# A change to a kernel

A Trainium2 kernel in raw Bass. Each change is traced through the code before it is run; then its result is given, and at the end why.

## The inputs

The reference program's inputs, by name, type and shape:

~~~text
x: float32 [8, 128, 256]
ctx_2048: float32 [8, 128, 256]
mask_BxSxS2_ff0: float32 [8, 128, 128]
mask_BxS2_bk0: bool [8, 128]
g_xattn: float32 [4]
g_ffn: float32 [4]
L0_xattn_ssm_kernel: float32 [16, 256]
L0_xattn_D: float32 [16]
L0_ffn_router_w: float32 [32, 256]
L0_ffn_e_bias: float32 [32]
L0_ffn_W_gate: float32 [32, 256, 128]
L0_ffn_W_up: float32 [32, 256, 128]
L0_ffn_W_down: float32 [32, 128, 256]
L0_ffn_shared_gate: float32 [256, 256]
L0_ffn_shared_up: float32 [256, 256]
L0_ffn_shared_down: float32 [256, 256]
L1_xattn_Wq: float32 [256, 256]
L1_xattn_bq: float32 [256]
L1_xattn_Wkv: float32 [256, 512]
L1_xattn_bkv: float32 [512]
L1_xattn_Wp: float32 [256, 256]
L1_xattn_bp: float32 [256]
L1_ffn_router_w: float32 [16, 256]
L1_ffn_router_bias: float32 [16]
L1_ffn_Wu: float32 [16, 256, 128]
L1_ffn_Wg: float32 [16, 256, 128]
L1_ffn_Wd: float32 [16, 128, 256]
L1_ffn_Su: float32 [1, 256, 256]
L1_ffn_Sg: float32 [1, 256, 256]
L1_ffn_Sd: float32 [1, 256, 256]
L2_xattn_Wq: float32 [256, 256]
L2_xattn_bq: float32 [256]
L2_xattn_Wk: float32 [256, 256]
L2_xattn_bk: float32 [256]
L2_xattn_Wv: float32 [256, 256]
L2_xattn_bv: float32 [256]
L2_ffn_gate_w: float32 [1024, 256]
L2_ffn_gate_b: float32 [1024]
L2_ffn_val_w: float32 [1024, 256]
L2_ffn_val_b: float32 [1024]
L2_ffn_out_w: float32 [256, 1024]
L2_ffn_out_b: float32 [256]
L3_ffn_Wg: float32 [256, 8]
L3_ffn_w1: float32 [8, 256, 1024]
L3_ffn_w2: float32 [8, 1024, 256]
~~~

## The kernel

This version passes the check below. Parts that the changes do not touch are left out, as marked.

~~~python
from contextlib import ExitStack
import concourse.bass as bass
from concourse import mybir
P = 128
NT = 8
T = P * NT
D = 256
DC = D // P
LN_EPS = 1e-5
MAGIC = 12582912.0
F32 = mybir.dt.float32
BF16 = mybir.dt.bfloat16
# ... lines 13 to 16 left out
AX = mybir.AxisListType
ARENA = 25 * 1024
LAST = 8
class Chain:
    def __init__(self, eng, sem):
        self.eng, self.sem, self.n = eng, sem, 0
    def mark(self, ins):
        self.n += 1
        return ins.then_inc(self.sem, 1)
    def wait(self):
        self.eng.wait_ge(self.sem, self.n)
    def step(self, ins):
        self.mark(ins)
        self.wait()
def build(nc, A, out):
    ctx = ExitStack()
    sems = {}
    def sem(name):
        if name not in sems:
            sems[name] = ctx.enter_context(nc.semaphore(name))
        return sems[name]
    def sb(name, shape, dt=F32):
        return ctx.enter_context(nc.sbuf_tensor(name, shape, dt))
    with ctx:
        psum = ctx.enter_context(nc.psum_tensor("psum", [P, 8 * 512], F32))
        bank = [psum[:, i * 512:(i + 1) * 512] for i in range(8)]
        x = sb("x", [P, NT, D])
        xn = sb("xn", [P, NT, D])
        xnT = sb("xnT", [P, DC, T])
        ctok = sb("ctok", [P, NT, D])
        cT = sb("cT", [P, DC, T])
        ident = sb("ident", [P, P])
        identb = sb("identb", [P, P], BF16)
# ... lines 50 to 58 left out
        arena = sb("arena", [P, ARENA])
        wring = sb("wring", [P, 10 * 1024])
        class Region:
            def __init__(self, buf, size):
                self.buf, self.at, self.size = buf, 0, size
            def f32(self, *shape):
                n = 1
                for s in shape:
                    n *= s
                v = self.buf[:, self.at:self.at + n]
                self.at += n
                assert self.at <= self.size, self.at
                return shaped(v, shape)
            def bf16(self, *shape):
                n = 1
                for s in shape:
                    n *= s
                words = (n + 1) // 2
                v = self.buf[:, self.at:self.at + words].bitcast(BF16)
                self.at += words
                assert self.at <= self.size, self.at
                return shaped(v, shape)
# ... lines 81 to 86 left out
        def bcast(ap, axis, n):
            dims = [list(d) for d in ap.ap]
            dims.insert(axis, [0, n])
            return bass.AP(tensor=ap.tensor, offset=ap.offset, ap=dims)
        def ln_vector(dve, seq, k):
            if k == 0:
                dve.wait_ge(sem("x_loaded"), 16)
            for t in range(NT):
                seq.mark(nc.vector.bn_stats(stats[:, t, :], x[:, t, :]))
            seq.wait()
            for t in range(NT):
                seq.mark(nc.vector.bn_aggr(mv[:, t, :], stats[:, t, :]))
            seq.wait()
            nc.vector.tensor_scalar(var_eps[:], mv[:, :, 1], LN_EPS, None, ALU.add).then_inc(sem("var_ready"), 1)
            dve.wait_ge(sem("std_ready"), k + 1)
            seq.step(nc.vector.reciprocal(rstd[:], std[:]))
            seq.step(nc.vector.tensor_tensor(newt[:], rstd[:], rstd[:], ALU.mult))
            seq.step(nc.vector.tensor_tensor(newt[:], newt[:], var_eps[:], ALU.mult))
            seq.step(nc.vector.tensor_scalar(newt[:], newt[:], -0.5, 1.5, ALU.mult, ALU.add))
            seq.step(nc.vector.tensor_tensor(rstd[:], rstd[:], newt[:], ALU.mult))
            for t in range(NT):
                nc.vector.tensor_scalar(xn[:, t, :], x[:, t, :], mv[:, t, 0:1], rstd[:, t:t + 1],
                                        ALU.subtract, ALU.mult).then_inc(sem("xn_ready"), 1)
        def ln_scalar(act, k):
            act.wait_ge(sem("var_ready"), k + 1)
            nc.scalar.activation(std[:], var_eps[:], ACT.Sqrt).then_inc(sem("std_ready"), 1)
            if k != 5:
                evacuate_T(act, xnT, sem("xnT_blocks"), sem("xnT_ready"), turned(k))
        def turned(k):
            return k if k < 5 else k - 1
        def evacuate_T(act, dst, blocks, ready, k):
            for half in range(2):
                for c in range(DC):
                    act.wait_ge(blocks, 4 * k + 2 * half + c + 1)
                    nc.scalar.copy(dst[:, c, half * 512:(half + 1) * 512], bank[2 * half + c][:]).then_inc(ready, 1)
        def transpose_T(pe, src, blocks, before_half=None):
# ... lines 123 to 130 left out
        def ln_tensor(pe, k):
            transpose_T(pe, xn, sem("xnT_blocks"), lambda half: pe.wait_ge(sem("xn_ready"), NT * k + 4 * (half + 1)))
# ... lines 133 to 152 left out
        def l0x_scalar(act):
# ... lines 154 to 157 left out
            evacuate_T(act, cT, sem("cT_blocks"), sem("cT_ready"), 0)
            for half in range(2):
                for c in range(DC):
                    act.wait_ge(sem("cTr_blocks"), 2 * half + c + 1)
                    nc.scalar.copy(cTr[:, c, half * 512:(half + 1) * 512], bank[4 + 2 * half + c]).then_inc(sem("cTr_ready"), 1)
            ln_scalar(act, 0)
        def l0x_gpsimd(pool):
            nc.gpsimd.memset(ident[:], 0.0).then_inc(sem("pool_consts"), 1)
            nc.gpsimd.memset(identb[:], 0.0).then_inc(sem("pool_consts"), 1)
# ... lines 167 to 179 left out
            nc.gpsimd.tensor_tensor(kpad[:, P:P + 1], kpad[:, P:P + 1], dcol[:], ALU.add).then_inc(sem("kpad_ready"), 2)
# ... lines 181 to 189 left out
        def l0x_tensor(pe):
# ... lines 191 to 199 left out
            pe.wait_ge(sem("xnT_ready"), 4)
# ... lines 201 to 217 left out
        def l0x_vector(dve, seq):
            ln_vector(dve, seq, 0)
            dve.wait_ge(sem("xnT_ready"), 4)
            for h in range(H0):
# ... lines 222 to 225 left out
                for c in range(DC):
                    q = xnT[:, c, :].rearrange("p (b s) -> p b s", b=NT)[:, :, h * HD0:(h + 1) * HD0]
                    nc.vector.tensor_tensor(prod[:, s, c, :].rearrange("p (b j i) -> p b j i", b=NT, j=HD0),
                                            bank[2 * s + c][:].rearrange("p (b j i) -> p b j i", b=NT, j=HD0),
                                            bcast(q, 2, HD0), ALU.mult).then_inc(sem("prod_ready"), 1)
                dve.wait_ge(sem("prod_ready"), DC * (h + 1))
                nc.vector.tensor_reduce(
                    z.rearrange("p c (b s) -> p (c b) s", b=NT)[:, :, h * HD0:(h + 1) * HD0],
                    prod[:, s].rearrange("p c (b j i) -> p (c b) j i", b=NT, j=HD0),
                    AX.X, ALU.add).then_inc(sem("z_ready"), 1)
# ... lines 236 to 243 left out
        class Moe:
# ... lines 245 to 274 left out
            def sem(self, what):
                return sem(f"moe_{what}")
            def wait(self, eng, what, n):
                eng.wait_ge(self.sem(what), n + self.before.get(what, 0))
# ... lines 279 to 283 left out
            def clear_rows(self, sp):
                sp.wait_ge(sem("zeros_ready"), 1)
                sp.dma_start(self.x_dram[0:self.slots, :].rearrange("(g p) d -> p g d", p=P),
                             bcast(zeros[:], 1, self.blocks)).then_inc(self.sem("cleared"), 16)
# ... lines 288 to 302 left out
            def slots_vector(self, dve, seq, ps):
# ... lines 304 to 319 left out
                nc.vector.tensor_tensor(self.idx_to[:], self.idx_f, self.spare[:], ALU.add).then_inc(self.sem("idx_ready"), 1)
# ... lines 321 to 350 left out
            def rows_scalar(self, act):
                n = 0
                for g0 in range(0, self.blocks, 4):
                    for c in range(DC):
                        self.wait(act, "rowsT_blocks", n + 1)
                        w = min(4, self.blocks - g0) * P
                        nc.scalar.copy(self.rowsT[:, c, g0 * P:g0 * P + w], bank[2 + n % 2][:, 0:w]).then_inc(self.sem("rowsT_ready"), 1)
                        n += 1
            def gather_gpsimd(self, pool):
# ... lines 360 to 362 left out
                for t in range(NT):
                    for k in range(self.K):
                        if n >= 8:
                            self.wait(pool, "added", n - 7)
# ... lines 367 to 371 left out
            def combine_vector(self, dve):
                n = 0
                for t in range(NT):
                    for k in range(self.K):
                        dve.wait_ge(sem(f"gathered{n % 8}"), 16 * (n // 8 + 1) + self.before.get("gathered", 0))
                        if k:
                            self.wait(dve, "added", n)
                        nc.vector.scalar_tensor_tensor(x[:, t, :], self.gathered[:, n % 8, :], self.kweight[:, t, k:k + 1],
                                                       x[:, t, :], ALU.mult, ALU.add).then_inc(self.sem("added"), 1)
                        n += 1
                self.wait(dve, "added", n)
        class Dense:
# ... lines 384 to 386 left out
            def sem(self, what):
                return sem(f"dense_{what}")
            def wait(self, eng, what, n):
                per_chunk = 4 if what in ("down_done", "x_added") else 2
                eng.wait_ge(self.sem(what), n + per_chunk * self.earlier)
# ... lines 392 to 430 left out
            def vector(self, dve, seq):
# ... lines 432 to 439 left out
                def down(m):
                    for v in range(4 * m, 4 * m + 4):
# ... lines 442 to 445 left out
                        if self.scale is None:
                            nc.vector.scalar_tensor_tensor(x[:, t:t + 2, :].rearrange("p a d -> p (a d)"), bank[4 + v % 4][:],
                                                           tg[:, self.gate:self.gate + 1],
                                                           x[:, t:t + 2, :].rearrange("p a d -> p (a d)"),
                                                           ALU.mult, ALU.add).then_inc(self.sem("x_added"), 1)
                        else:
                            for i in range(2):
                                ins = nc.vector.scalar_tensor_tensor(x[:, t + i, :], bank[4 + v % 4][:, i * D:(i + 1) * D],
# ... lines 454 to 465 left out
        before = sb("before", [P, P], BF16)
# ... lines 467 to 469 left out
        E0, K0, C0, NG0, TOPG = 32, 4, 40, 8, 3
        GE = E0 // NG0
        r = Region(arena, ARENA)
        moe0 = Moe("moe0", E0, K0, C0, 4, r.f32(E0 * C0 // P, D), r, 4)
# ... lines 474 to 490 left out
        RING0 = 8
# ... lines 492 to 502 left out
        def l0f_sync2(sp):
            moe0.load_rows_sync(sp)
            with sp.Fori(1, E0 // RING0) as it:
                for s in range(RING0):
                    sp.wait_ge(sem("w0_used"), (it - 1) * RING0 + s + 1)
# ... lines 508 to 514 left out
        def l0f_gpsimd2(pool):
            moe0.scatter_gpsimd(pool)
            moe0.gather_gpsimd(pool)
        def l0f_tensor(pe):
            ln_tensor(pe, 1)
            pe.wait_ge(sem("xnT_ready"), 8)
            pe.wait_ge(sem("l0f_small_loaded"), 48)
            for t in range(NT):
                for c in range(DC):
                    last = nc.tensor.matmul(bank[4][:, t * E0:(t + 1) * E0], xnT[:, c, t * P:(t + 1) * P], rw0[:, c, :],
                                            start=(c == 0), stop=(c == DC - 1))
            last.then_inc(sem("router0_done"), 1)
            moe0.positions_tensor(pe, bank[5])
            moe0.wait(pe, "idx_ready", 2)
            shared0.tensor(pe)
            moe0.rows_tensor(pe)
            with pe.Fori(0, E0 // RING0) as it:
                def up(s):
                    e = it * RING0 + s
# ... lines 534 to 536 left out
                    for j in range(2):
                        for c in range(DC):
                            last = nc.tensor.matmul(bank[s % 2][:, j * 64:j * 64 + C0], w0[:, s, (j * DC + c) * P:(j * DC + c + 1) * P],
                                                    moe0.rowsT[:, c, bass.ds(e * C0, C0)], start=(c == 0), stop=(c == DC - 1))
                    last.then_inc(sem("up0_done"), 1)
                def down(s):
                    e = it * RING0 + s
# ... lines 544 to 548 left out
                for s in range(RING0 + 1):
                    if s < RING0:
# ... lines 551 to 553 left out
                pe.wait_ge(sem("y0_ready"), it * RING0 + RING0)
        def l0f_scalar(act):
            ln_scalar(act, 1)
# ... lines 557 to 559 left out
            moe0.rows_scalar(act)
            with act.Fori(0, E0 // RING0) as it:
                for s in range(RING0 + 1):
                    e = it * RING0 + s
                    if s < RING0:
# ... lines 565 to 568 left out
                    if s:
                        act.wait_ge(sem("w0_used"), e)
                        nc.scalar.copy(y0[0:C0, bass.ds(e - 1, 1), :].rearrange("p o d -> p (o d)"), bank[2 + (s - 1) % 2][0:C0, 0:D])\
                          .then_inc(sem("y0_ready"), 1)
                act.wait_ge(sem("y0_ready"), it * RING0 + RING0)
                act.dma_start(moe0.y_dram[bass.ds(it * RING0 * C0, RING0 * C0), :].rearrange("(e c) d -> c e d", c=C0),
                              y0[0:C0, bass.ds(it * RING0, RING0), :]).then_inc(moe0.sem("y_stored"), 16)
        def l0f_vector(dve, seq):
            ln_vector(dve, seq, 1)
            dve.wait_ge(sem("scores0_ready"), 1)
            dve.wait_ge(sem("l0f_small_loaded"), 48)
            seq.mark(nc.vector.memset(gval[:, :, NG0:2 * NG0], NONE))
            seq.mark(nc.vector.memset(mval[:, :, E0:E0 + 8], NONE))
            seq.step(nc.vector.tensor_tensor(biased, scores0, bcast(ebias[:], 1, NT), ALU.add))
            m = biased.rearrange("p t (g m) -> p (t g) m", m=GE)
            hi1, lo1, hi2, lo2, top, mid, low, second = gtmp
            seq.mark(nc.vector.tensor_tensor(hi1, m[:, :, 0], m[:, :, 1], ALU.max))
            seq.mark(nc.vector.tensor_tensor(lo1, m[:, :, 0], m[:, :, 1], ALU.min))
            seq.mark(nc.vector.tensor_tensor(hi2, m[:, :, 2], m[:, :, 3], ALU.max))
            seq.step(nc.vector.tensor_tensor(lo2, m[:, :, 2], m[:, :, 3], ALU.min))
            seq.mark(nc.vector.tensor_tensor(top, hi1, hi2, ALU.max))
            seq.mark(nc.vector.tensor_tensor(mid, hi1, hi2, ALU.min))
            seq.step(nc.vector.tensor_tensor(low, lo1, lo2, ALU.max))
            seq.step(nc.vector.tensor_tensor(second, mid, low, ALU.max))
            seq.step(nc.vector.tensor_tensor(gval[:, :, 0:NG0], top.rearrange("p (t g) -> p t g", t=NT),
                                             second.rearrange("p (t g) -> p t g", t=NT), ALU.add))
            top_mask(seq, gval, gtop, grep, NG0, TOPG, gmask)
            seq.step(nc.vector.tensor_tensor(mval[:, :, 0:E0].rearrange("p t (g m) -> p t g m", m=GE),
                                             biased.rearrange("p t (g m) -> p t g m", m=GE), bcast(gmask, 3, GE), ALU.mult))
            seq.step(nc.vector.tensor_scalar(mval[:, :, 0:E0], mval[:, :, 0:E0], 0.0, None, ALU.add))
            top_mask(seq, mval, mtop, mrep, E0, K0, moe0.sel)
            nc.vector.tensor_copy(moe0.selb, moe0.sel).then_inc(moe0.sem("sel_ready"), 1)
            seq.step(nc.vector.tensor_tensor(moe0.weight, moe0.sel, scores0, ALU.mult))
            seq.step(nc.vector.tensor_reduce(wsum, moe0.weight, AX.X, ALU.add))
            seq.step(nc.vector.tensor_scalar(wsum, wsum, 1e-20, None, ALU.add))
            seq.step(nc.vector.reciprocal(wsum, wsum))
            seq.step(nc.vector.scalar_tensor_tensor(moe0.weight, moe0.weight, 2.5, bcast(wsum, 2, E0), ALU.mult, ALU.mult))
            moe0.slots_vector(dve, seq, bank[5])
            shared0.vector(dve, seq)
            with dve.Fori(0, E0 // RING0) as it:
                for s in range(RING0):
                    e = it * RING0 + s
                    dve.wait_ge(sem("silu0_done"), e + 1)
                    if s >= 2:
# ... lines 613 to 618 stand in the diff
                seq.mark(nc.vector.max(top8[:, t, :], val[:, t, 0:n]))
            seq.wait()
            seq.step(nc.vector.memset(top8[:, :, k:8], NONE))
            for t in range(NT):
                seq.mark(nc.vector.match_replace(rep[:, t, :], top8[:, t, :], val[:, t, :], TAKEN))
            seq.wait()
            seq.step(nc.vector.tensor_scalar(mask, rep[:, :, 0:n], TAKEN, None, ALU.is_equal))
        H2, HD2 = 16, 16
        ROWS = 64
        LN255 = 5.541263545158426
        wq2 = sb("wq2", [P, DC, D])
        wkv2 = sb("wkv2", [P, DC, 2 * D])
        wp2 = sb("wp2", [P, DC, D])
# ... lines 632 to 645 stand in the diff
        zs2 = r.f32(H2, NT)
# ... lines 647 to 652 stand in the diff
        tmp2 = xn[:]
        qa2 = r.bf16(NT, H2, ROWS)
# ... lines 655 to 661 stand in the diff
        rT2 = r.bf16(SLOTS2, T)
        o2 = r.f32(NT, D)
        oT2 = r.f32(DC, T)
        def bf(i):
            return bank[i].bitcast(BF16)
        GH2 = 512 // (NT * HD2)
        def l1x_sync(sp):
            for dst, src in ((wq2[:], A["l1_wq"].rearrange("(c p) n -> p c n", p=P)),
                             (wkv2[:], A["l1_wkv"].rearrange("(c p) n -> p c n", p=P)),
                             (wp2[:], A["l1_wp"].rearrange("(c p) n -> p c n", p=P)),
                             (bqk2[:, 0, :], A["l1_bq"].rearrange("(o n) -> o n", o=1).to_broadcast([P, D])),
                             (bqk2[:, 1, :], A["l1_bkv"][0:D].rearrange("(o n) -> o n", o=1).to_broadcast([P, D])),
                             (bv2[:], A["l1_bv"]),
                             (bp2[:], A["l1_bp"].rearrange("(o n) -> o n", o=1))):
                sp.dma_start(dst, src).then_inc(sem("l1x_loaded"), 16)
# ... lines 677 to 719 stand in the diff
                h, t = n // NT, n % NT
                lo = ROWS * (h % 2)
                if n >= 2:
                    pe.wait_ge(sem("e2_ready"), n - 1)
                for half in range(2):
                    last = nc.tensor.matmul(bank[2 * (n % 2) + half], qT2[lo:lo + 3 * HD2, h // 2, t * P:(t + 1) * P],
                                            kT2[lo:lo + 3 * HD2, h // 2, half * 512:(half + 1) * 512], start=True, stop=True)
                last.then_inc(sem("scores2_done"), 1)
            def turn(n):
# ... lines 729 to 731 left out
                for j in range(NT):
                    last = nc.tensor.transpose(bf(4 + n % SLOTS2)[:, j * P:(j + 1) * P], r2[:, n % SLOTS2, j * P:(j + 1) * P], identb[:])
                last.then_inc(sem("rT2_blocks"), 1)
            def values(n):
# ... lines 736 to 739 left out
                for j in range(NT):
                    last = nc.tensor.matmul(bank[7][:, (h % GH2 * NT + t) * HD2:(h % GH2 * NT + t + 1) * HD2], rT2[:, n % SLOTS2, j * P:(j + 1) * P],
                                            v2[:, j, h * HD2:(h + 1) * HD2], start=(j == 0), stop=(j == NT - 1))
                last.then_inc(sem("values2_done"), 1)
            U = H2 * NT
# ... lines 745 to 751 left out
            pe.wait_ge(sem("o2_ready"), H2 // GH2)
            pe.wait_ge(sem("ones_row_ready"), 1)
            transpose_T(pe, o2, sem("oT2_blocks"))
            pe.wait_ge(sem("oT2_ready"), 4)
            for t in range(NT):
                ps = bank[4 + t // 2][:, t % 2 * D:(t % 2 + 1) * D]
                nc.tensor.matmul(ps, ones_row[:], bp2[:], start=True, stop=False)
                for c in range(DC):
                    last = nc.tensor.matmul(ps, oT2[:, c, t * P:(t + 1) * P], wp2[:, c, :], start=False, stop=(c == DC - 1))
# ... lines 761 to 773 stand in the diff
            nc.scalar.copy(ka[:, :, 0:HD2], kd).then_inc(sem("ka2_high"), 1)
# ... lines 775 to 782 stand in the diff
                act.wait_ge(sem("bias2_ready"), n + 1)
                if n >= SLOTS2:
                    act.wait_ge(sem("r2_ready"), n - SLOTS2 + 1)
                nc.scalar.activation(e2[:, n % SLOTS2, :], psum[:, n % 2 * T:(n % 2 + 1) * T], ACT.Exp, bias=bias2[:, n:n + 1],
                                     scale=s2[:, 0, t * H2 + h:t * H2 + h + 1], accum_out=zs2[:, h, t:t + 1]).then_inc(sem("e2_ready"), 1)
            def copy_T(n):
                act.wait_ge(sem("rT2_blocks"), n + 1)
                if n >= SLOTS2:
                    act.wait_ge(sem("values2_done"), n - SLOTS2 + 1)
                nc.scalar.copy(rT2[:, n % SLOTS2, :], bf(4 + n % SLOTS2)).then_inc(sem("rT2_ready"), 1)
            U = H2 * NT
            for n in range(U + 2):
                if n < U:
                    exp(n)
                if n >= 2:
                    copy_T(n - 2)
            for half in range(2):
                for c in range(DC):
# ... lines 801 to 856 stand in the diff
            def top(n):
                h, t = n // NT, n % NT
                dve.wait_ge(sem("scores2_done"), n + 1)
                seq.step(nc.vector.tensor_reduce(nmax2[:, n:n + 1], psum[:, n % 2 * T:(n % 2 + 1) * T], AX.X, ALU.max, negate=True))
                nc.vector.tensor_scalar(bias2[:, n:n + 1], nmax2[:, n:n + 1], s2[:, 0, t * H2 + h:t * H2 + h + 1], LN255,
                                        ALU.mult, ALU.add).then_inc(sem("bias2_ready"), 1)
            def to_integers(n):
                dve.wait_ge(sem("e2_ready"), n + 1)
                if n >= SLOTS2:
                    dve.wait_ge(sem("rT2_blocks"), n - SLOTS2 + 1)
                nc.vector.tensor_scalar(r2[:, n % SLOTS2, :], e2[:, n % SLOTS2, :], MAGIC, MAGIC, ALU.add, ALU.subtract)\
                  .then_inc(sem("r2_ready"), 1)
            def scale_out(g):
                seq.step(nc.vector.reciprocal(rz2[:, g * GH2:(g + 1) * GH2, :], zs2[:, g * GH2:(g + 1) * GH2, :]))
                dve.wait_ge(sem("values2_done"), GH2 * NT * (g + 1))
                nc.vector.tensor_tensor(
                    o2.rearrange("p t (h d) -> p h t d", d=HD2)[:, g * GH2:(g + 1) * GH2],
                    bank[7].rearrange("p (h t d) -> p h t d", h=GH2, t=NT),
                    bcast(rz2[:, g * GH2:(g + 1) * GH2, :], 3, HD2), ALU.mult).then_inc(sem("o2_ready"), 1)
            dve.wait_ge(sem("qkT2_ready"), H2)
            dve.wait_ge(sem("vi2_ready"), 1)
            U = H2 * NT
# ... lines 879 to 885 left out
            scale_out(H2 // GH2 - 1)
            for b in range(4):
                dve.wait_ge(sem("proj2_done"), b + 1)
                seq.mark(nc.vector.scalar_tensor_tensor(x[:, 2 * b:2 * b + 2, :].rearrange("p a d -> p (a d)"), bank[4 + b],
                                                        tg[:, 1:2], x[:, 2 * b:2 * b + 2, :].rearrange("p a d -> p (a d)"),
                                                        ALU.mult, ALU.add))
            seq.wait()
        def small_softmax_vector(dve, seq, n, E, ps, shifted, probs, mx, total):
            dve.wait_ge(sem("router_logits"), n)
            lg = ps[:, 0:NT * E].rearrange("p (t e) -> p t e", t=NT)
            seq.step(nc.vector.tensor_reduce(mx, lg, AX.X, ALU.max))
            nc.vector.tensor_tensor(shifted, lg, bcast(mx, 2, E), ALU.subtract).then_inc(sem("router_shifted"), 1)
            dve.wait_ge(sem("router_exp"), n)
            seq.step(nc.vector.tensor_reduce(total, probs, AX.X, ALU.add))
            seq.step(nc.vector.reciprocal(total, total))
            seq.step(nc.vector.tensor_tensor(probs, probs, bcast(total, 2, E), ALU.mult))
# ... lines 902 to 904 left out
        def router_tensor(pe, E, w, ps):
            for t in range(NT):
                for c in range(DC):
                    last = nc.tensor.matmul(ps[:, t * E:(t + 1) * E], xnT[:, c, t * P:(t + 1) * P], w[:, c, :],
# ... lines 909 to 913 left out
        r = Region(arena, ARENA)
# ... lines 915 to 922 left out
        hid3 = r.f32(2, T)
        scr3 = r.f32(2, 512)
        W3 = 10 * 1024 // 768
        w3_at = [(RING0 + s) % W3 for s in range(W3)]
        def w3(m):
            a = w3_at[m % W3] * 768
            return wring[:, a:a + 768]
        def loaded3(pe, m):
            slot = w3_at[m % W3]
            pe.wait_ge(sem(f"ring_loaded{slot}"), 16 * (m // W3 + 1 + (E0 // RING0 if slot < RING0 else 0)))
        def scale3(m, t):
            return mix3[:, t, m:m + 1] if m < E3 else tg[:, 5:6]
        dense3 = Dense("dense3", N3, 5, w3, loaded3, hid3, scr3, scale=scale3, earlier=2)
        def l1f_sync(sp):
# ... lines 937 to 942 stand in the diff
                if m >= W3:
                    dense3.wait(sp, "down_done", 4 * (m - W3) + 4)
                sp.dma_start(w3(m), A["l1_experts"][m]).then_inc(sem(f"ring_loaded{w3_at[m % W3]}"), 16)
        def l1f_tensor(pe):
            ln_tensor(pe, 3)
            pe.wait_ge(sem("xnT_ready"), 16)
            pe.wait_ge(sem("l1f_small_loaded"), 32)
            router_tensor(pe, E3, rw3, bank[6])
            dense3.tensor(pe)
            if LAST >= 6:
                wsum_tensor(pe)
        def l1f_scalar(act):
            ln_scalar(act, 3)
            small_softmax_scalar(act, 1, shifted3, probs3)
            dense3.scalar(act)
            if LAST >= 6:
                wabs_scalar(act)
        def l1f_vector(dve, seq):
            ln_vector(dve, seq, 3)
            dve.wait_ge(sem("l1f_small_loaded"), 32)
            small_softmax_vector(dve, seq, 1, E3, bank[6], shifted3, probs3, mx3, total3)
            seq.mark(nc.vector.memset(val3[:, :, E3:E3 + 8], NONE))
            seq.step(nc.vector.tensor_tensor(val3[:, :, 0:E3], bank[6][:, 0:NT * E3].rearrange("p (t e) -> p t e", t=NT),
                                             bcast(rbias3[:], 1, NT), ALU.add))
            top_mask(seq, val3, top3, rep3, E3, 2, mix3)
            seq.step(nc.vector.tensor_tensor(mix3, mix3, probs3, ALU.mult))
            seq.step(nc.vector.tensor_reduce(total3, mix3, AX.X, ALU.add))
            seq.step(nc.vector.reciprocal(total3, total3))
            seq.step(nc.vector.scalar_tensor_tensor(mix3, mix3, tg[:, 5:6], bcast(total3, 2, E3), ALU.mult, ALU.mult))
            nc.vector.engine_nop().then_inc(sem("mix3_ready"), 1)
            dense3.vector(dve, seq)
            if LAST >= 6:
# ... lines 975 to 979 left out
        r = Region(arena, ARENA)
        r.at = 19 * 1024
# ... lines 982 to 987 left out
        r = Region(arena, ARENA)
        qT4 = r.f32(DC, T)
        kT4 = r.f32(DC, T)
# ... lines 991 to 998 left out
        class Attention:
            def __init__(self, name, gate, q, k, v, earlier):
                self.name, self.gate, self.q, self.k, self.v, self.earlier = name, gate, q, k, v, earlier
            def sem(self, what):
                return sem(f"attn_{what}")
            def wait(self, eng, what, n):
                per_run = NT if what in ("p_ready", "out_done") else 2
                eng.wait_ge(self.sem(what), n + per_run * self.earlier)
# ... lines 1007 to 1022 left out
            def scalar(self, act):
# ... lines 1024 to 1027 left out
                for i in range(2):
                    self.wait(act, "p_blocks", i + 1)
                    nc.scalar.copy(pT4[:, 4 * i:4 * i + 4, :].rearrange("p b q -> p (b q)"), bank[6 + i]).then_inc(self.sem("pT_ready"), 1)
            def vector(self, dve, seq, mask, offset=None, valid=None):
                for i in range(2):
                    four = slice(4 * i, 4 * i + 4)
                    self.wait(dve, "scores_done", i + 1)
                    seq.step(nc.vector.scalar_tensor_tensor(s4[:, four, :], bank[4 + i].rearrange("p (b k) -> p b k", b=4), D ** -0.5,
                                                            mask[:, four, :], ALU.mult, ALU.add if offset is None else ALU.mult))
                    if offset is not None:
                        seq.step(nc.vector.tensor_tensor(s4[:, four, :], s4[:, four, :], offset[:, four, :], ALU.add))
                    nc.vector.tensor_reduce(nmax4[:, four], s4[:, four, :], AX.X, ALU.max, negate=True).then_inc(self.sem("nmax_ready"), 1)
# ... lines 1040 to 1051 left out
        def l2x_sync(sp):
            sp.wait_ge(sem("proj2_done"), 4)
            for dst, src in ((mask4, A["mask4"].rearrange("b q k -> q b k")),
# ... lines 1055 to 1057 left out
                sp.dma_start(dst, src).then_inc(sem("l2x_loaded"), 16)
# ... lines 1059 to 1063 left out
        def l2x_tensor(pe):
            ln_tensor(pe, 4)
            pe.wait_ge(sem("xnT_ready"), 20)
# ... lines 1067 to 1088 left out
        def l2x_scalar(act):
# ... lines 1090 to 1097 left out
            for b in range(4):
                act.wait_ge(sem("v4_done"), b + 1)
                nc.scalar.copy(v4[:, 2 * b:2 * b + 2, :].rearrange("p t d -> p (t d)"), bank[b]).then_inc(sem("v4_ready"), 1)
# ... lines 1101 to 1115 left out
        r.at = 14 * 1024
# ... lines 1117 to 1123 left out
        r.at = 10 * 1024
# ... lines 1125 to 1159 left out
        def ternary_vector(dve, seq):
# ... lines 1161 to 1167 left out
            for j in range(3):
                nc.vector.tensor_scalar(w5q[:, j, :], w5[:, j, :], MAGIC, None, ALU.subtract).then_inc(sem("w5q_ready"), 1)
# ... lines 1170 to 1211 left out
        def l2f_scalar(act):
            ln_scalar(act, 5)
            for n in range(2):
                act.wait_ge(sem("xqT5_blocks"), n + 1)
                nc.scalar.copy(xqT5[:, :, n * 512:(n + 1) * 512], bf(n).rearrange("p (c t) -> p c t", c=DC)).then_inc(sem("xqT5_ready"), 1)
            for t in range(NT + 2):
# ... lines 1218 to 1220 left out
                if t >= 2:
# ... lines 1222 to 1224 left out
                    nc.scalar.copy(hqT5[:, t % 2, :], bf(4 + t % 2)).then_inc(sem("hqT5_ready"), 1)
                if 1 <= t <= NT:
# ... lines 1227 to 1229 left out
                    nc.scalar.activation(hq5[:, (t - 1) % 2, :], h5[:, (t - 1) % 2, :], ACT.Copy, bias=-MAGIC).then_inc(sem("hq5_ready"), 1)
        def gam_vector(dve, seq):
            dve.wait_ge(sem("wsum_done"), 1)
            seq.step(nc.vector.tensor_scalar(gam5[:], bank[0][:, 0:3], 1.0 / (D * HID), 1e-5, ALU.mult, ALU.max))
            nc.vector.reciprocal(igam5[:], gam5[:]).then_inc(sem("gam5_ready"), 1)
        def l2f_vector(dve, seq):
# ... lines 1236 to 1248 left out
            flat = xn[:].rearrange("p t d -> p (t d)")
            seq.step(nc.vector.tensor_scalar(flat, flat, -128.0, MAGIC, ALU.max, ALU.add))
            nc.vector.tensor_scalar(xq5.rearrange("p t d -> p (t d)"), flat, MAGIC, None, ALU.subtract).then_inc(sem("xq5_ready"), 1)
            dve.wait_ge(sem("l2f_bias_loaded"), 48)
            def linear(t, j, dst):
                dve.wait_ge(sem("up5_done"), 2 * t + j + 1)
                nc.vector.scalar_tensor_tensor(dst[:, t % 2, :], psum[:, j * HID:(j + 1) * HID], sx5[:, j, t:t + 1],
                                               bias5[:, j, :], ALU.mult, ALU.add).then_inc(sem("gv5_ready"), 1)
            def hidden(t):
# ... lines 1258 to 1267 left out
                nc.vector.tensor_scalar(h5[:, i, :], h5[:, i, :], igh5[:, i:i + 1], MAGIC, ALU.mult, ALU.add).then_inc(sem("h5_shifted"), 1)
# ... lines 1269 to 1287 left out
        def l3x_gpsimd(pool):
# ... lines 1289 to 1291 left out
            nc.gpsimd.tensor_scalar(off6, mask6, -1.0, 1e30, ALU.add, ALU.mult).then_inc(sem("mask6_steps"), 1)
        def l3x_tensor(pe):
            ln_tensor(pe, 6)
            pe.wait_ge(sem("xnT_ready"), 24)
# ... lines 1296 to 1334 left out
        def l3f_tensor(pe):
            ln_tensor(pe, 7)
            pe.wait_ge(sem("xnT_ready"), 28)
# ... lines 1338 to 1478 left out
        def _(dve):
            print("sems", len(sems))
            seq = Chain(dve, sem("vector_steps"))
# ... lines 1482 to 1496 left out
            dve.engine_nop().then_inc(sem("x_final"), 1)
# ... lines 1498 to 1545 left out
~~~

## The check

Each version is built for the chip and then run in the instruction-level simulator with its race detector on. The run must end, and the outputs must be finite and agree with the reference within bounds. A version can fail by a data race, a semaphore race, a deadlock, NaN or inf, wrong values, a read of memory that it has not written, or a refusal by the build. The simulator fills memory that was never written with NaN and refuses most reads of bytes that still belong to an earlier tile. The race detector takes semaphore waits and drains, with what follows from them, as order. Queue order serves between TensorE's matmuls and transposes, except in the row-tile case below; on another engine it does not order a compute instruction's write after an earlier compute instruction's read, whatever the distance. It also counts as data races, when nothing orders them, two engines on one PSUM bank and 32-partition quadrant, reads included; two matmuls from different row tiles of one tiling mode into one bank and quadrant; and two Pool instructions in which different Q7 cores both read or both write the same 16 partitions, the cores being counted from each operand's start partition. A wait on an engine's compute instruction covers its earlier compute instructions. Most reads of SBUF or PSUM bytes last written under another tensor's name are refused, padding included.

## Change 1, to the kernel above

~~~diff
--- before.py
+++ after.py
@@ -613,6 +613,8 @@
                         dve.wait_ge(sem("w0_used"), e - 1)
                     nc.vector.tensor_tensor(exp_h[:, s % 2, :], exp_s[:, s % 2, :], bank[s % 2][:, 64:64 + C0], ALU.mult)\
                       .then_inc(sem("h0_ready"), 1)
+            if LAST >= 3:
+                l1x_values_vector(dve, seq)
             moe0.combine_vector(dve)
         def top_mask(seq, val, top8, rep, n, k, mask):
             for t in range(NT):
@@ -632,14 +634,13 @@
         bqk2 = sb("bqk2", [P, 2, D])
         bv2 = sb("bv2", [P, DC])
         bp2 = sb("bp2", [1, D])
+        sv2 = sb("sv2", [P, DC])
+        isv2 = sb("isv2", [P, DC])
         ones_row = sb("ones_row", [1, P])
         r = Region(arena, ARENA)
         qT2 = r.bf16(H2 // 2, T)
         kT2 = r.bf16(H2 // 2, T)
         v2 = r.bf16(NT, D)
-        vT2 = r.f32(DC, T)
-        sv2 = r.f32(DC)
-        isv2 = r.f32(DC)
         am2 = r.f32(2, NT * H2)
         s2 = r.f32(2, NT * H2)
         is2 = r.f32(2, NT * H2)
@@ -647,6 +648,10 @@
         rz2 = r.f32(H2, NT)
         nmax2 = r.f32(H2 * NT)
         bias2 = r.f32(H2 * NT)
+        rv = Region(wring, 10 * 1024)
+        rv.at = RING0 * 768
+        vT2 = rv.f32(DC, T)
+        vi2 = rv.bf16(DC, T)
         overlay = r.at
         qf2 = r.f32(NT, D)
         kf2 = r.f32(NT, D)
@@ -655,7 +660,6 @@
         ka2 = r.bf16(NT, H2, ROWS)
         r = Region(arena, ARENA)
         r.at = overlay
-        vi2 = r.bf16(DC, T)
         SLOTS2 = 3
         e2 = r.f32(SLOTS2, T)
         r2 = r.bf16(SLOTS2, T)
@@ -677,43 +681,52 @@
         L1X_LOADS = 16 * 7
         def l1x_gpsimd(pool):
             nc.gpsimd.memset(ones_row[:], 1.0).then_inc(sem("ones_row_ready"), 1)
+            moe0.wait(pool, "added", NT * K0)
+            for buf in (qa2, ka2):
+                nc.gpsimd.memset(buf.rearrange("p t h r -> p (t h) r")[:, :, 3 * HD2:ROWS], 0.0).then_inc(sem("pads2_ready"), 1)
         def l1x_tensor(pe):
-            ln_tensor(pe, 2)
-            pe.wait_ge(sem("xnT_ready"), 12)
             pe.wait_ge(sem("l1x_loaded"), L1X_LOADS)
-            for j, (src, w) in enumerate(((xnT, wq2[:, :, :]), (cT, wkv2[:, :, 0:D]))):
-                for t in range(NT):
-                    for c in range(DC):
-                        last = nc.tensor.matmul(bank[4 * j + t // 2][:, t % 2 * D:(t % 2 + 1) * D], src[:, c, t * P:(t + 1) * P],
-                                                w[:, c, :], start=(c == 0), stop=(c == DC - 1))
-                    if t % 2:
-                        last.then_inc(sem("qk2_done"), 1)
-            pe.wait_ge(sem("qkf2_ready"), 4)
             for f in range(DC):
                 for half in range(2):
                     for c in range(DC):
                         last = nc.tensor.matmul(bank[2 * f + half], wkv2[:, c, D + f * P:D + (f + 1) * P],
                                                 cT[:, c, half * 512:(half + 1) * 512], start=(c == 0), stop=(c == DC - 1))
                     last.then_inc(sem("v2_done"), 1)
+            def project(first, src, w):
+                for t in range(NT):
+                    for c in range(DC):
+                        last = nc.tensor.matmul(bank[first + t // 2][:, t % 2 * D:(t % 2 + 1) * D], src[:, c, t * P:(t + 1) * P],
+                                                w[:, c, :], start=(c == 0), stop=(c == DC - 1))
+                    if t % 2:
+                        last.then_inc(sem("qk2_done"), 1)
+            project(4, cT, wkv2[:, :, 0:D])
+            pe.wait_ge(sem("vf2_ready"), 4)
+            ln_tensor(pe, 2)
+            pe.wait_ge(sem("xnT_ready"), 12)
+            project(0, xnT, wq2[:])
             for n in range(H2):
-                src = qa2 if n < H2 // 2 else ka2
+                src = ka2 if n < H2 // 2 else qa2
                 if n == 0:
-                    pe.wait_ge(sem("qkf2_ready"), 8)
-                if n % (H2 // 2) == 0:
-                    pe.wait_ge(sem("qa2_ready"), 3) if n == 0 else pe.wait_ge(sem("ka2_ready"), 4)
+                    pe.wait_ge(sem("qkf2_ready"), 4)
+                    pe.wait_ge(sem("pads2_ready"), 2)
+                    pe.wait_ge(sem("ka2_ready"), 1)
+                if n == H2 // 2:
+                    pe.wait_ge(sem("qa2_ready"), 1)
                 if n >= 4:
                     pe.wait_ge(sem("qkT2_ready"), n - 3)
                 for t in range(NT):
                     last = nc.tensor.transpose(bf(4 + n % 4)[:, t * P:(t + 1) * P],
                                                src[:, t, 2 * (n % 8):2 * (n % 8) + 2, :].rearrange("p a b -> p (a b)"), identb[:])
                 last.then_inc(sem("qkT2_blocks"), 1)
-            pe.wait_ge(sem("vi2_ready"), 1)
-            for t in range(NT):
-                for c in range(DC):
-                    last = nc.tensor.transpose(bf(t // 4)[:, (t % 4 * DC + c) * P:(t % 4 * DC + c + 1) * P],
-                                               vi2[:, c, t * P:(t + 1) * P], identb[:])
-                if t % 4 == 3:
-                    last.then_inc(sem("v2_blocks"), 1)
+                if n == H2 // 2 - 1:
+                    pe.wait_ge(sem("vi2_ready"), 1)
+                    pe.wait_ge(sem("qkf2_ready"), 8)
+                    for t in range(NT):
+                        for c in range(DC):
+                            last = nc.tensor.transpose(bf(t // 4)[:, (t % 4 * DC + c) * P:(t % 4 * DC + c + 1) * P],
+                                                       vi2[:, c, t * P:(t + 1) * P], identb[:])
+                        if t % 4 == 3:
+                            last.then_inc(sem("v2_blocks"), 1)
             pe.wait_ge(sem("v2_ready"), 2)
             pe.wait_ge(sem("qkT2_ready"), H2)
             def scores(n):
@@ -761,13 +774,13 @@
                 if t % 2:
                     last.then_inc(sem("proj2_done"), 1)
         def l1x_scalar(act):
-            ln_scalar(act, 2)
             act.wait_ge(sem("l1x_loaded"), L1X_LOADS)
             for f in range(DC):
                 for half in range(2):
                     act.wait_ge(sem("v2_done"), 2 * f + half + 1)
                     nc.scalar.activation(vT2[:, f, half * 512:(half + 1) * 512], bank[2 * f + half], ACT.Identity,
                                          bias=bv2[:, f:f + 1]).then_inc(sem("vf2_ready"), 1)
+            ln_scalar(act, 2)
             act.wait_ge(sem("kd2_ready"), 1)
             kd = kf2.rearrange("p t (h d) -> p (t h) d", h=H2)
             ka = ka2.rearrange("p t h r -> p (t h) r")
@@ -775,8 +788,13 @@
             act.wait_ge(sem("kd2_ready"), 2)
             nc.scalar.copy(ka[:, :, HD2:2 * HD2], tmp2.rearrange("p t (h d) -> p (t h) d", h=H2)).then_inc(sem("ka2_high"), 1)
             for n in range(H2):
+                if n == H2 // 2:
+                    act.wait_ge(sem("qi2_ready"), 1)
+                    qa = qa2.rearrange("p t h r -> p (t h) r")
+                    nc.scalar.copy(qa[:, :, 0:3 * HD2].rearrange("p n (a d) -> p n a d", a=3),
+                                   bcast(qf2.rearrange("p t (h d) -> p (t h) d", h=H2), 2, 3)).then_inc(sem("qa2_ready"), 1)
                 act.wait_ge(sem("qkT2_blocks"), n + 1)
-                dst = (qT2 if n < H2 // 2 else kT2)[:, n % 8, :]
+                dst = (kT2 if n < H2 // 2 else qT2)[:, n % 8, :]
                 nc.scalar.copy(dst, bf(4 + n % 4)).then_inc(sem("qkT2_ready"), 1)
             def exp(n):
                 h, t = n // NT, n % NT
@@ -801,56 +819,52 @@
                     act.wait_ge(sem("oT2_blocks"), 2 * half + c + 1)
                     nc.scalar.activation(oT2[:, c, half * 512:(half + 1) * 512], bank[2 * half + c], ACT.Copy,
                                          scale=sv2[:, c:c + 1]).then_inc(sem("oT2_ready"), 1)
+        def l1x_values_vector(dve, seq):
+            dve.wait_ge(sem("vf2_ready"), 4)
+            seq.step(nc.vector.tensor_reduce(sv2[:], vT2, AX.X, ALU.max, apply_absolute_value=True))
+            seq.step(nc.vector.tensor_scalar(sv2[:], sv2[:], 1.0 / 127.0, 1e-8, ALU.mult, ALU.max))
+            seq.step(nc.vector.reciprocal(isv2[:], sv2[:]))
+            for c in range(DC):
+                seq.mark(nc.vector.tensor_scalar(vT2[:, c, :], vT2[:, c, :], isv2[:, c:c + 1], MAGIC, ALU.mult, ALU.add))
+            seq.wait()
+            nc.vector.tensor_scalar(vi2, vT2, MAGIC, None, ALU.subtract).then_inc(sem("vi2_ready"), 1)
         def l1x_vector(dve, seq):
             ln_vector(dve, seq, 2)
             dve.wait_ge(sem("l1x_loaded"), L1X_LOADS)
-            seq.mark(nc.vector.memset(qa2, 0.0))
-            seq.mark(nc.vector.memset(ka2, 0.0))
-            for j, dst in enumerate((qf2, kf2)):
+            def take(j, dst, first, n):
                 for b in range(4):
-                    dve.wait_ge(sem("qk2_done"), 4 * j + b + 1)
-                    nc.vector.tensor_tensor(dst[:, 2 * b:2 * b + 2, :], bank[4 * j + b].rearrange("p (a d) -> p a d", a=2),
-                                            bcast(bqk2[:, j, :], 1, 2), ALU.add).then_inc(sem("qkf2_ready"), 1)
-            dve.wait_ge(sem("qkf2_ready"), 8)
-            for j, src in enumerate((qf2, kf2)):
-                seq.mark(nc.vector.tensor_reduce(am2[:, j, :], src.rearrange("p t (h d) -> p (t h) d", h=H2), AX.X, ALU.max,
-                                                 apply_absolute_value=True))
-            seq.wait()
-            for j, by in enumerate((HD2 ** -0.5 / 127.0, 1.0 / 127.0)):
-                seq.mark(nc.vector.tensor_scalar(s2[:, j, :], am2[:, j, :], by, 1e-8, ALU.mult, ALU.max))
-            seq.wait()
-            seq.step(nc.vector.reciprocal(is2[:].rearrange("p j n -> p (j n)"), s2[:].rearrange("p j n -> p (j n)")))
-            seq.step(nc.vector.tensor_scalar(is2[:, 0, :], is2[:, 0, :], HD2 ** -0.5, None, ALU.mult))
+                    dve.wait_ge(sem("qk2_done"), n + b + 1)
+                    seq.mark(nc.vector.tensor_tensor(dst[:, 2 * b:2 * b + 2, :], bank[first + b].rearrange("p (a d) -> p a d", a=2),
+                                                     bcast(bqk2[:, j, :], 1, 2), ALU.add))
+                seq.wait()
+                nc.vector.engine_nop().then_inc(sem("qkf2_ready"), 4)
             def integers(j, src):
                 v3 = src.rearrange("p t (h d) -> p (t h) d", h=H2)
                 flat = src.rearrange("p t d -> p (t d)")
+                seq.step(nc.vector.tensor_reduce(am2[:, j, :], v3, AX.X, ALU.max, apply_absolute_value=True))
+                scale = (HD2 ** -0.5, 1.0)[j]
+                seq.step(nc.vector.tensor_scalar(s2[:, j, :], am2[:, j, :], scale / 127.0, 1e-8, ALU.mult, ALU.max))
+                seq.step(nc.vector.reciprocal(is2[:, j, :], s2[:, j, :]))
+                if j == 0:
+                    seq.step(nc.vector.tensor_scalar(is2[:, 0, :], is2[:, 0, :], scale, None, ALU.mult))
                 seq.step(nc.vector.tensor_tensor(v3, v3, bcast(is2[:, j, :], 2, HD2), ALU.mult))
-                seq.step(nc.vector.tensor_scalar(flat, flat, 127.0, -127.0, ALU.min, ALU.max))
-                seq.step(nc.vector.tensor_scalar(flat, flat, MAGIC, MAGIC, ALU.add, ALU.subtract))
-            integers(0, qf2)
-            qa = qa2.rearrange("p t h r -> p (t h) r")
-            nc.vector.tensor_copy(qa[:, :, 0:3 * HD2].rearrange("p n (a d) -> p n a d", a=3),
-                                  bcast(qf2.rearrange("p t (h d) -> p (t h) d", h=H2), 2, 3)).then_inc(sem("qa2_ready"), 3)
-            integers(1, kf2)
+                return nc.vector.tensor_scalar(flat, flat, MAGIC, MAGIC, ALU.add, ALU.subtract)
+            take(1, kf2, 4, 0)
+            seq.step(integers(1, kf2))
             k3 = kf2.rearrange("p t (h d) -> p (t h) d", h=H2)
             t3 = tmp2.rearrange("p t (h d) -> p (t h) d", h=H2)
             ka = ka2.rearrange("p t h r -> p (t h) r")
             nc.vector.tensor_tensor(k3, k3, bcast(s2[:, 1, :], 2, HD2), ALU.mult).then_inc(sem("kd2_ready"), 1)
+            take(0, qf2, 0, 4)
             dve.wait_ge(sem("ka2_high"), 1)
+            dve.wait_ge(sem("kd2_ready"), 1)
+            dve.wait_ge(sem("xnT_blocks"), 12)
             nc.vector.tensor_tensor(t3, k3, ka[:, :, 0:HD2], ALU.subtract).then_inc(sem("kd2_ready"), 1)
+            q_last = integers(0, qf2)
+            q_last.then_inc(sem("qi2_ready"), 1)
             dve.wait_ge(sem("ka2_high"), 2)
             dve.wait_ge(sem("kd2_ready"), 2)
-            nc.vector.tensor_tensor(ka[:, :, 2 * HD2:3 * HD2], t3, ka[:, :, HD2:2 * HD2], ALU.subtract).then_inc(sem("ka2_ready"), 4)
-            dve.wait_ge(sem("vf2_ready"), 4)
-            seq.step(nc.vector.tensor_reduce(sv2, vT2, AX.X, ALU.max, apply_absolute_value=True))
-            seq.step(nc.vector.tensor_scalar(sv2, sv2, 1.0 / 127.0, 1e-8, ALU.mult, ALU.max))
-            seq.step(nc.vector.reciprocal(isv2, sv2))
-            for c in range(DC):
-                seq.mark(nc.vector.tensor_scalar(vT2[:, c, :], vT2[:, c, :], isv2[:, c:c + 1], 127.0, ALU.mult, ALU.min))
-            seq.wait()
-            seq.step(nc.vector.tensor_scalar(vT2, vT2, -127.0, MAGIC, ALU.max, ALU.add))
-            dve.wait_ge(sem("qa2_ready"), 3)
-            nc.vector.tensor_scalar(vi2, vT2, MAGIC, None, ALU.subtract).then_inc(sem("vi2_ready"), 1)
+            nc.vector.tensor_tensor(ka[:, :, 2 * HD2:3 * HD2], t3, ka[:, :, HD2:2 * HD2], ALU.subtract).then_inc(sem("ka2_ready"), 1)
             for b in range(2):
                 dve.wait_ge(sem("v2_blocks"), b + 1)
                 nc.vector.tensor_copy(v2[:, 4 * b:4 * b + 4, :].rearrange("p t d -> p (t d)"), bf(b)).then_inc(sem("v2_ready"), 1)
@@ -937,6 +951,7 @@
             sp.dma_start(rw3[:], A["l1_router"].rearrange("(c p) e -> p c e", p=P)).then_inc(sem("l1f_small_loaded"), 16)
             sp.dma_start(rbias3[:], A["l1_rbias"].rearrange("(o n) -> o n", o=1).to_broadcast([P, E3])).then_inc(sem("l1f_small_loaded"), 16)
         def l1f_sync2(sp):
+            sp.wait_ge(sem("v2_blocks"), 2)
             for m in range(N3):
                 if m == W3 - RING0:
                     sp.wait_ge(sem("w0_used"), E0)
~~~

### Trace

1. Hunks in order.
- `l0f_vector` gains `l1x_values_vector` before `combine_vector`.
- `sv2`, `isv2` become own tensors; `vT2`, `vi2` move to `wring` from word 6144; the arena layout shifts.
- `l1x_gpsimd` waits on `added` and clears pad columns of `qa2`, `ka2`.
- `l1x_tensor` does v first (banks 0-3), then k (banks 4-7), LN 2, q (banks 0-3). Transposes go k then q, with v transposes after n=7.
- `l1x_scalar` evacuates v before `ln_scalar`, and makes the `qa2` copy at n=8.
- `l1x_vector` is rebuilt around `take` and `integers`, and the clamps go.
- `l1f_sync2` waits for `v2_blocks` 2.

2. Space in `wring`. `rv.at = 8*768 = 6144`; `vT2` takes 2·1024 words to 8192; `vi2` takes 2048/2 = 1024 words to 9216, below 10240. `Region` asserts the same bound. The arena loses 2052 words before `overlay`, so it shrinks. The two new tensors add 8 bytes each per partition, which is small.

3. Does the ring DMA collide? `w3_at` is [8,9,10,11,12,0,...]; slot 8 begins at word 6144, exactly `vT2`. The first five loads would overwrite it, but `sp.wait_ge(sem("v2_blocks"), 2)` comes first. Both increments sit on PE transposes that read `vi2`, and PE waited `vi2_ready`, whose DVE instruction follows the DVE reads of `vT2`. The layer 0 ring occupies words 0-6143. Ordered.

4. Could that new wait hang? `v2_blocks` needs `l1x_loaded`, 112, issued by `l1x_sync`. If `l1f_sync2` stood before `l1x_sync` on sp, a cycle would form. The call order is in lines left out. For m≥13 the passing code has sp wait on dense3's `down_done`, which would already demand `l1x_sync` first, but N3 is not printed. No printed line shows a cycle. The same holds for the Pool queue: `l1x_gpsimd` must follow `gather_gpsimd`, since `added` 32 needs the gathers; that order is left out too.

5. PSUM at the start of `l1x_tensor`. v matmuls write banks 0-3. The last trip of `l0f_tensor` waits `y0_ready` 32, so ACT's reads of banks 2 and 3 are over, and its earlier reads of banks 0 and 1 with them. DVE's last `exp_h` read of bank 1 feeds the last `down`; the wait on `h0_ready` is in left-out lines, unchanged. Banks 4-7 under `project(4, ...)` were last read in `shared0.vector` and the slot work, before every h0 product on DVE. No conflict is visible.

6. Moving the values work early: is there a cycle? DVE waits `vf2_ready` 4; ACT's four evacuations need `v2_done` 1..4; PE needs `y0_ready` 32 and the loads. ACT's last y0 copy needs `w0_used` 32 from PE, which needs h0 products issued before the new call. `combine_vector` waits on gathers, and their stores were issued by ACT before v. Nothing upstream needs `added`. It advances.

7. Values chain on DVE. reduce, scale, reciprocal are `step`s; the two `vT2[:, c, :]` instructions are marked and `seq.wait()` follows before `vi2`. Removed clamp: |v|·(127/max) is at most about 127 plus rounding error, and adding MAGIC rounds that to 127. The zero case keeps the 1e-8 floor. Results are unchanged. The later ACT reader `scale=sv2[:, c:c+1]` fits the new [P, 2] tensor, written long before.

8. LN 2 on PE: banks 0-3 are rewritten by `transpose_T` after `vf2_ready` 4, so ACT has read v. ACT then evacuates xnT, PE waits `xnT_ready` 12 and `project(0, ...)` rewrites banks 0-3. `qk2_done` runs 1..4 for banks 4-7, then 5..8 for 0-3. `take(1, kf2, 4, 0)` waits 1..4; `take(0, qf2, 0, 4)` waits 5..8, first with bank 0 complete, last with bank 3. DVE and PE then work in different banks. cT was written by ACT before LN 0, and PE has since waited later ACT work.

9. `take` gathers completion with `seq.wait()` and then `engine_nop` increments `qkf2_ready` by 4. The wait precedes the nop, so 4 and 8 mean bank reads finished. PE at n=0 needs 4 before touching banks 4-7, and needs 8 before `bf(0)`, `bf(1)`. Good.

10. xn as scratch: may DVE write `t3` while PE still transposes xn? The new `dve.wait_ge(sem("xnT_blocks"), 12)` covers it: 4 blocks per LN, k=2 gives 9..12. `kd2_ready` 1 orders k3's write before the read. ACT copies tmp2 after `kd2_ready` 2; DVE touches only qf2 meanwhile, and the last subtraction waits `ka2_high` 2 and `kd2_ready` 2.

11. `integers(0, qf2)`: s2 row 0 is am·0.25/127 with the floor, and `is2` is its reciprocal times 0.25, as before. All but the last are stepped; the returned one raises `qi2_ready` to 1. ACT waits it, then copies [P,128,3,16] with a stride-0 third dim into qa columns 0-47: matching shapes, three free dims, SBUF to SBUF, legal on ACT. Clamp removal closes as in step 7.

12. Pads. Old DVE memsets cleared whole buffers; now Pool clears columns 48-63 only. Columns 0-47 of ka come from two ACT copies and the DVE subtraction, those of qa from one ACT copy. PE waits `pads2_ready` 2, `ka2_ready` 1, and `qa2_ready` 1 at n=8, so no byte is unwritten. Do the Pool writes hit live arena data? `added` 32 is DVE's last combine; DVE had waited `vf2_ready` 4 (ACT y0 work, and PE reads through `v2_done`) and every gather, hence the y stores. Both memsets start at partition 0, so each core keeps its own rows. Pool touches no PSUM.

13. Transpose loop by hand. n=0..3: k pairs into banks 4-7; n=4 waits `qkT2_ready` 1; n=7 waits 4, then v transposes. n=8 waits `qa2_ready`, which ACT reaches after blocks 1..8, all issued already; then `qkT2_ready` 5. n=15 waits 12. ACT's destination is kT2 for n<8, qT2 after, matching `src`. DVE copies `bf(0)` while PE may write bank 1: separate banks. No mutual wait.

14. Overlay reuse: e2 covers qf2 and part of kf2. ACT itself read both, and the Trainium skill does not say queue order protects ACT here. The first exp waits `bias2_ready`, after DVE waited `qkT2_ready` 16, which covers those ACT reads. r2, rT2 and o2 over kf2, qa2 and ka2 come after PE's transposes through the same chain.

15. Weighing: every printed access has a closing wait. The riskiest is the `wring` sharing, closed by `sp.wait_ge(sem("v2_blocks"), 2)`. What stays open is only left-out queue order on sp and Pool. The forecast is a pass, with a deadlock the most likely alternative.

Verdict before the run: it passes the check (chance of passing: 85 in 100).

### Result

The version passed the check.

## Why change 1 passed

A near version failed with a data race:

~~~text
RaceCondition: Single-core race (core 0)
WRITE(arena) without proper synchronization with prior op WRITE(arena) that updates gathered5 to 16, but this WRITE only waited on gathered5 >= 0. The prior op is SDMA packets on SWDGE queue 0 (qPoolDynamic) engines 0,1,2,3,4,5,6,7,8,9,10,11,12,13,14,15 (#39 on engine 0).
Prior Instruction I-443 :  PL DMACopy out=[dt.float32@arena_set+9056:[[25600, 128], [1, 256]]] in=[dt.float32@moe0_y_dram_set:[[256, 1280], [1, 256]], dt.int32@moe0_idx_from_set+5:[[32, 128], [1, 1]], R[Pool_last_index_441]] queue=qPoolDynamic mode=Copy oob_is_err=True cce_op=AluOpType.bypass single_packet=False ant_dge_precooked=False  update:S[gathered5]+=16
[cut]
~~~

From that version to this one:

~~~diff
--- before.py
+++ after.py
@@ -635,4 +635,6 @@
         bv2 = sb("bv2", [P, DC])
         bp2 = sb("bp2", [1, D])
+        sv2 = sb("sv2", [P, DC])
+        isv2 = sb("isv2", [P, DC])
         ones_row = sb("ones_row", [1, P])
         r = Region(arena, ARENA)
@@ -640,6 +642,4 @@
         kT2 = r.bf16(H2 // 2, T)
         v2 = r.bf16(NT, D)
-        sv2 = r.f32(DC)
-        isv2 = r.f32(DC)
         am2 = r.f32(2, NT * H2)
         s2 = r.f32(2, NT * H2)
@@ -822,7 +822,7 @@
         def l1x_values_vector(dve, seq):
             dve.wait_ge(sem("vf2_ready"), 4)
-            seq.step(nc.vector.tensor_reduce(sv2, vT2, AX.X, ALU.max, apply_absolute_value=True))
-            seq.step(nc.vector.tensor_scalar(sv2, sv2, 1.0 / 127.0, 1e-8, ALU.mult, ALU.max))
-            seq.step(nc.vector.reciprocal(isv2, sv2))
+            seq.step(nc.vector.tensor_reduce(sv2[:], vT2, AX.X, ALU.max, apply_absolute_value=True))
+            seq.step(nc.vector.tensor_scalar(sv2[:], sv2[:], 1.0 / 127.0, 1e-8, ALU.mult, ALU.max))
+            seq.step(nc.vector.reciprocal(isv2[:], sv2[:]))
             for c in range(DC):
                 seq.mark(nc.vector.tensor_scalar(vT2[:, c, :], vT2[:, c, :], isv2[:, c:c + 1], MAGIC, ALU.mult, ALU.add))
~~~

Moving `l1x_values_vector` ahead of `combine_vector` puts layer 1 work in front of the waits on layer 0's gathers. `combine_vector` is where DVE waits on `gathered{n % 8}`, so nothing the moved function writes may share bytes with a gather still in flight.

In the near version `sv2` and `isv2` were `r.f32(DC)` in the arena. `qT2` and `kT2` take 4096 words each and `v2` takes 1024, so `sv2` sits at 9216-9217 and `isv2` at 9218-9219. The message puts the output of gather I-443 at `arena_set+9056`, 256 words wide: 9056-9311, covering both. It raises `gathered5` to 16, while the later write had waited only for 0. The second instruction is cut from the message; it is likely the `tensor_reduce` into `sv2`, the first arena write of the moved function.

This version keeps the early call and makes both names their own tensors, `sb("sv2", [P, DC])` and `sb("isv2", [P, DC])`. `vT2` and `vi2` lie in `wring` from word 6144, so the early function writes no arena byte. The deciding rule comes from the message and agrees with the DMA skill page: bytes under a DMA are ordered by a wait for its full completion count.

On a chip. No chip run of this version is shown, and a pass in the simulator leaves that open.

The trace in hindsight. The forecast was right. Steps 1 and 7 note that `sv2` has its own tensor, but no step asks why, and step 15 names `wring` as the riskiest; the arena overlap with a gather in flight went unseen. Step 3 is false: "The first five loads would overwrite it". `vT2` ends at 8192, so three slots (8-10) reach it, and four (8-11) reach `vT2` or `vi2`; slot 12 starts at 9216. Step 14 is false: "r2, rT2 and o2 over kf2, qa2 and ka2". `o2` ends where `ka2` begins; only `oT2` covers `ka2`. Step 10 is too narrow where it says "DVE touches only qf2 meanwhile": `integers(0, qf2)` also writes row 0 of `am2`, `s2` and `is2`, none of which ACT's copy of `tmp2` uses. Steps 4, 5 and 12 rested partly on left-out lines; the pass settles the sp and Pool queue-order doubts for the simulator.

To carry over. When a function is moved ahead of the waits that used to precede it, compute the word range of every buffer it writes, small statistics included, and compare it with what DMAs in flight write in the same arena.
